# A change to a kernel

A Trainium2 kernel in raw Bass. Each change is traced through the code before it is run; then its result is given, and at the end why.

## The inputs

The reference program's inputs, by name, type and shape:

~~~text
L0_attn_hidden_states: float32 [8, 512, 128]
L0_attn_Wq: float32 [128, 128]
L0_attn_Wk: float32 [128, 128]
L0_attn_Wv: float32 [128, 128]
L0_attn_Wg: float32 [128, 128]
L0_attn_Wo: float32 [128, 128]
L0_attn_lepe_w: float32 [128, 1, 5]
L0_attn_lepe_b: float32 [128]
L0_ffn_shared_gate: float32 [256, 128]
L0_ffn_shared_up: float32 [256, 128]
L0_ffn_shared_down: float32 [128, 256]
L0_ffn_gate_w: float32 [8, 128, 256]
L0_ffn_up_w: float32 [8, 128, 256]
L0_ffn_down_w: float32 [8, 256, 128]
L0_ffn_router_w: float32 [8, 128]
L0_ffn_routing_bias: float32 [8]
~~~

## The kernel

This version passes the check below. Parts that the changes do not touch are left out, as marked.

~~~python
from contextlib import ExitStack
import numpy as np
import concourse.bass as bass
from concourse import mybir
P = 128
ALU = mybir.AluOpType
ACT = mybir.ActivationFunctionType
AX = mybir.AxisListType
F32 = mybir.dt.float32
F32R = mybir.dt.float32r
BF16 = mybir.dt.bfloat16
I32 = mybir.dt.int32
B, S, D = 8, 512, 128
T = S // P
NH, DK = 8, 16
E = 8
I = 256
HALVES = I // P
GU = 2 * I
EW = 2 * GU + I
TAPS = 5
PAD = TAPS // 2
VW = D + 2
EPS = 1e-5
LN_LINKS = 3
ROUTE_LINKS = 15
PLACE_LINKS = 6
NA = 5
GROUPS = (((1,0),(1,1),),((1,2),(1,3),(1,4),),((1,5),(1,6),(1,7),),((3,0),(3,1),),((3,2),(3,3),(3,4),),((3,5),(3,6),),((3,7),),)
NG = len(GROUPS)
XT, XB, HB, YB, GB, YG, ROOMS, POOL = 6, 5, 4, 3, 3, 3, 2, 4
PACE, HOP, NEAR = 160, 14, 10
HOP_PE, ADDRESS = 20, 11
LOADED, COLD = 4, 340
WARM = 20
LETTERS = "".join(chr(c) for c in range(35, 126) if c not in (39, 92))
URGENCY = (
# ... lines 38 to 55 left out
BLANK = 2 * T * D
def blocks(g):
    return 2 * T * len(GROUPS[g]) + E - 1
def pairs(g):
    return (blocks(g) + 1) // 2
def width(g, n):
    return min(2, blocks(g) - 2 * n)
def tiles(g):
    return T * len(GROUPS[g])
ROOM = max(blocks(g) for g in range(NG)) * P
LOADS = ([(("x", 0), 256, 1), (("squares",), 128, 1), (("router",), 4, 1), (("x", 1), 256, 1), (("tables",), 52, 1),
# ... lines 67 to 69 left out
def group_of(l, b):
    return next(g for g, members in enumerate(GROUPS) if (l, b) in members)
class Plan:
    def __init__(self):
        self.ops, self.line = {}, {}
        self.pair, self.first_pair = [], {}
        for g in range(NG):
            self.first_pair[g] = len(self.pair)
            self.pair += [(g, n) for n in range(pairs(g))]
        self.describe()
        self.search()
    UNORDERED = ("front", "silu", "hid", "sdown", "add", "out", "scatter", "gather")
    def op(self, key, engine, length, *needs, lands=0):
        needs = [n for n in needs if n]
        if engine and key[0] not in self.UNORDERED:
            line = key[:2] if len(key) > 2 and key[0] != "tap" else key[:1]
            if line in self.line:
                needs.append(self.line[line])
            self.line[line] = key
        self.ops[key] = (engine, length, needs, lands)
    def describe(self):
        op = self.op
        at, channel = 72, 0
        for key, kb, transfers in LOADS:
# ... lines 94 to 130 left out
            free += tuple(("scatter", g, n) for n in range(2 * tiles(g)))
# ... lines 132 to 139 left out
    def shared(self, l, b):
        op = self.op
        for half in range(HALVES):
            u = ("S", l, b, half)
            first = ("logits", l, b) if half == 0 else ("front", ("S", l, b, 0), 0)
            self.unit(u, ("lo", l, b), ("cut_shared_lo",), first)
            self.gated(u)
        op(("sdown", l, b), "PE", 182, ("hid", ("S", l, b, 1)))
        op(("add", l, b, "shared"), "DVE", 60, ("sdown", l, b))
    def unit(self, u, *needs, halves=2):
        if halves == 2:
            self.op(("front", u, 1), "PE", 73, *needs)
            needs = (("front", u, 1),)
        self.op(("front", u, 0), "PE", 73, *needs)
    def gated(self, u):
        self.op(("silu", u), "ACT", 50, ("front", u, 0))
        self.op(("hid", u), "DVE", 60, ("silu", u))
# ... lines 157 to 184 left out
    def experts(self, g):
        op = self.op
        done = [("store", self.first_pair[g] + n) for n in range(pairs(g))]
        for l, b in GROUPS[g]:
            for n in range(2 * T):
                op(("gather", l, b, n), "POOL", 126, *done, lands=200)
                done = [("gather", l, b, n)]
            op(("add", l, b, "first"), "DVE", 106, ("gather", l, b, 2 * T - 1), ("weigh", g))
            op(("add", l, b, "second"), "DVE", 106, ("add", l, b, "first"))
    def routed(self, r, g, n):
        op, u = self.op, ("R", r)
        def back(name, steps, *more):
            return (name, r - steps, *more) if r >= steps else None
        scattered = [("scatter", g, m) for m in range(2 * tiles(g))] if n == 0 else [("load", r - 1)]
# ... lines 199 to 214 left out
        def last(name):
            return (name, b - 1) if b else None
# ... lines 217 to 247 left out
    HELD = {"turn": "lo", "logits": "bias", "count": "based", "kv": "mask", "den": "invert", "spread": "rden_bc", "num": "attend", "project": "attended",
            "pair_turn": "pair_lo", "hidden_turn": "hT_copy", "down": "y_copy", "sdown": "add"}
    BETWEEN = ("pair_turn", "hidden_turn", "down", "regs", "pair_hi", "pair_lo", "silu", "hid", "hT_copy", "y_copy",
# ... lines 251 to 285 left out
    ROUTING = ("clamp", "sigmoid", "inverse", "probs", "best", "second", "choose", "count", "based", "place", "table",
               "weigh")
    def freed(self, n):
        u = self.units[n]
        if u[0] == "R":
            return ("hid", u), ("hid", u)
        if u[0] == "S":
            return ("hid", u), ("hid", u)
        b = u[1]
        return {"Q": (("q_cos", b), ("q_sin", b)), "VG": (("vT", b), ("og", b)), "KV": (("v_tok", b), ("v_tok", b))}[u[2]]
    def hop(self, key):
        return HOP_PE if self.ops[key][0] == "PE" else HOP
    def family(self, key):
        return (key[0], *key[1][0:3]) if key[0] in ("front", "silu", "hid") else key[0:3]
    def search(self):
        serial = {key: n for n, key in enumerate(self.ops)}
        families = list(dict.fromkeys(self.family(key) for key, o in self.ops.items() if o[0]))
        shift = {f: (LETTERS.index(c) - 44) / 10 for f, c in zip(families, URGENCY, strict=True)}
        self.schedule({key: (self.urgency(key) + shift[self.family(key)], self.stage(key), serial[key])
                       for key, o in self.ops.items() if o[0]})
    def schedule(self, rank):
# ... lines 307 to 321 left out
        for key, o in ops.items():
# ... lines 323 to 326 left out
        def finish(key):
            for user in users.get(key, ()):
                missing[user] -= 1
                if missing[user] == 0:
                    admit(user)
        def admit(key):
            engine, length, needs, lands = ops[key]
            t = 0
            for n in needs:
                o = ops[n]
                t = max(t, end[n] + (o[3] + self.hop(n) if o[0] != engine else 6))
            if engine is None:
                start[key], end[key] = 0, 0
                finish(key)
            else:
                ready_at[key] = t
                waiting.add(key)
        def after(key):
            return end[key] + ops[key][3] + self.hop(key) if key in end else None
# ... lines 346 to 384 left out
        def settle(key, t):
            name = key[0]
            if name == "front" and (key[2] == 1 or (*key[0:2], 1) not in ops):
                self.units.append(key[1])
                if key[1][0] in "RS":
                    self.hidden.append(key[1])
            if name in count:
                count[name] += 1
            if name == "sdown":
                self.shared_order.append(key[1:3])
            if name in self.HELD:
                i = min((i for i in range(POOL) if not bank[i] or after(bank[i]) is not None),
# ... lines 397 to 400 left out
            if name == "hi":
# ... lines 402 to 407 left out
                xt[i] = ("front", ("A", b, "VG") if l == 2 else ("S", l, b, 1), 0)
            if name == "gather" and key[3] == 0:
                i = min((i for i in range(YG) if not yg[i] or after(yg[i]) is not None),
                        key=lambda i: after(yg[i]) if yg[i] else 0)
# ... lines 412 to 414 left out
        for key in list(ops):
            if missing[key] == 0 and key not in end and key not in waiting:
                admit(key)
        while waiting:
            near = {}
            for key in waiting:
# ... lines 421 to 424 left out
                t = max(t, ready_at[key], free[engine])
                if key[0] in ("scatter", "gather"):
                    t = max(t, last_move + PACE)
                near.setdefault(engine, []).append((t, key))
            best = None
            for engine, candidates in near.items():
# ... lines 431 to 446 left out
            free[engine] = end[key]
            if key[0] in ("scatter", "gather"):
                last_move = t
            self.order[engine].append(key)
            finish(key)
        return True
    def through(self, key):
        t = self.start[key]
        return tuple(sum(1 for u in self.units if self.end.get(("front", u, j), t) + HOP <= t) for j in (1, 0))
def build(nc, x, wq, wqp, wk, wv, wg, wo, lepe_w, lepe_b, sgate, sup, sdown, gate_w, up_w, down_w,
          router, cos_f, sin_f, cos_t, sin_t, blockmask, headmask, tables, squares, out):
    plan = Plan()
# ... lines 459 to 463 left out
    with ExitStack() as ctx:
        def sb(name, shape, dt=F32):
            return ctx.enter_context(nc.sbuf_tensor(name, shape, dt))
        def ps(name, shape=(P, 512)):
            return ctx.enter_context(nc.psum_tensor(name, list(shape), F32))
        def sem(name):
            return ctx.enter_context(nc.semaphore(name))
# ... lines 471 to 480 left out
        QQ, KV, VG = slice(0, 2 * D), slice(2 * D, 4 * D), slice(3 * D, 5 * D)
# ... lines 482 to 486 left out
        NBMAX = ROOM // P
# ... lines 488 to 494 left out
        X = sb("X", [P, B, T, D])
        xn = sb("xn", [P, B, T, D])
        xt_hi = [sb(f"xt_hi{i}", [P, S], F32R) for i in range(XT)]
        xt_lo = [sb(f"xt_lo{i}", [P, S], F32R) for i in range(XT)]
# ... lines 499 to 501 left out
        minus_half = sb("minus_half", [P, T])
        groups = range(NG)
        wsel = [sb(f"wsel{g}", [P, 2, tiles(g)]) for g in groups]
        onehot = [sb(f"onehot{g}", [P, 2, tiles(g), E]) for g in groups]
        chosen = [sb(f"chosen{g}", [P, tiles(g) + 1, E], BF16) for g in groups]
        places = [sb(f"places{g}", [P, 2, tiles(g)], I32) for g in groups]
        offsets = [sb(f"offsets{g}", [P, blocks(g)], I32) for g in groups]
        TMAX = max(tiles(g) for g in groups)
        L_of = [sb(f"L{i}", [P, TMAX, E]) for i in range(2)]
        L = [L_of[g % 2][:, 0:tiles(g)] for g in groups]
# ... lines 512 to 537 left out
        sorted_rows = [nc.dram_tensor(f"x_sorted{i}", [ROOM, D], F32).ap() for i in range(ROOMS)]
        x_sorted = [sorted_rows[g % ROOMS][0:blocks(g) * P] for g in groups]
        y_sorted = [nc.dram_tensor(f"y_sorted{g}", [blocks(g) * P, D], F32).ap() for g in groups]
        x_loaded = [sem(f"x_loaded{b}") for b in range(B)]
# ... lines 542 to 550 left out
        earlier_done, half_set, ones_set, pads_set = sem("earlier_done"), sem("half_set"), sem("ones_set"), sem("pads_set")
        half_ready, gu_ready, silu_done, h_done = sem("half_ready"), sem("gu_ready"), sem("silu_done"), sem("h_done")
        xb_loaded = [sem(f"xb_loaded{i}") for i in range(XB)]
        y_stored = [sem(f"y_stored{i}") for i in range(YB)]
# ... lines 555 to 560 left out
        xn_done = {l: sem(f"xn_done{l}") for l in (1, 2, 3)}
        xnT_ready = {l: sem(f"xnT_ready{l}") for l in (1, 2, 3)}
        xt_hi_done = {l: sem(f"xt_hi_done{l}") for l in (1, 2, 3)}
        xt_lo_done = {l: sem(f"xt_lo_done{l}") for l in (1, 2, 3)}
        logits_ready = {l: sem(f"logits_ready{l}") for l in (1, 3)}
        bias_link = {l: sem(f"bias_link{l}") for l in (1, 3)}
        logits_read = {l: sem(f"logits_read{l}") for l in (1, 3)}
        clamped = sem("clamped")
        sig_done = sem("sig_done")
        route_link = sem("route_link")
        chosen_done = sem("chosen_done")
        weigh_link = sem("weigh_link")
        counts_ready = sem("counts_ready")
        counts_read = sem("counts_read")
        place_link = sem("place_link")
        pick_link = sem("pick_link")
        places_done = sem("places_done")
        offsets_done = sem("offsets_done")
        scattered = [sem(f"scattered{g}") for g in groups]
        gathered = [sem(f"gathered{b}") for b in range(B)]
        q_cos_done, q_sin_done, q_rot_done = sem("q_cos_done"), sem("q_sin_done"), sem("q_rot_done")
        k_copied, k_link, k_rot_done = sem("k_copied"), sem("k_link"), sem("k_rot_done")
        vT_done, v_tok_done, og_done = sem("vT_done"), sem("v_tok_done"), sem("og_done")
        kv_ready, kv_bd_done, den_ready, den_link = sem("kv_ready"), sem("kv_bd_done"), sem("den_ready"), sem("den_link")
        rden_done, widened, rbc_ready, rbc_done = (sem(n) for n in ("rden_done", "widened", "rbc_ready", "rbc_done"))
        conv0_done, conv_link, num_ready, att_done = sem("conv0_done"), sem("conv_link"), sem("num_ready"), sem("att_done")
        o_sum_done, oT_done, proj_ready = sem("o_sum_done"), sem("oT_done"), sem("proj_ready")
        stored = sem("stored")
        def wait(eng, s, value):
            if value > 0:
                eng.wait_ge(s, value)
        class Once:
            def __init__(self, eng):
                self.eng, self.reached = eng, {}
            def wait_ge(self, s, value):
                if value > self.reached.get(s, 0):
                    self.reached[s] = value
                    self.eng.wait_ge(s, value)
        def update(l, b, step):
            if step == "attention":
                return 4
            done = sorted(("first", "second", "shared"), key=lambda s: plan.start["add", l, b, s])
            return (0 if l == 1 else 4) + done.index(step) + 1
        def freed(n):
            u = units[n]
            if u[0] == "R":
                return (h_done, nth_hidden[u] + 1), (h_done, nth_hidden[u] + 1)
            if u[0] == "S":
                return (h_done, nth_hidden[u] + 1), (h_done, nth_hidden[u] + 1)
            b = u[1]
            return {"Q": ((q_cos_done, b + 1), (q_sin_done, b + 1)), "VG": ((vT_done, b + 1), (og_done, b + 1)),
                    "KV": ((v_tok_done, b + 1), (v_tok_done, b + 1))}[u[2]]
        def bank(u):
            return gu[nth_unit[u] % 2]
        def misc(*key):
            return pool_ps[plan.misc[key]]
        def run(engine, stages):
            for name, *key in plan.order[engine]:
                stages[name](*key)
        block = ctx.enter_context(nc.Block())
        aw_raw, router_raw = raw_attn[:, 0:NA * D], raw_attn[:, NA * D:]
        @block.sync
        def _(sp):
            once = Once(sp)
            def load_x(b):
                sp.dma_start(X[:, b], x[b].rearrange("(t p) d -> p t d", p=P)).then_inc(x_loaded[b], 16)
            def load(r):
                g, n = plan.pair[r]
                if n == 0:
                    once.wait_ge(scattered[g], 16 * 2 * tiles(g))
                wait(once, xbt_ready, r - XB + 1)
                k = width(g, n)
                sp.dma_start(xb[r % XB][:, 0:k], x_sorted[g][2 * n * P:(2 * n + k) * P].rearrange(
                    "(j p) d -> p j d", p=P)).then_inc(xb_loaded[r % XB], 16)
            def store(r):
                g, n = plan.pair[r]
                once.wait_ge(y_copied, r + 1)
                k = width(g, n)
                sp.dma_start(y_sorted[g][2 * n * P:(2 * n + k) * P].rearrange("(j p) d -> p j d", p=P),
                             ys[r % YB][:, 0:k]).then_inc(y_stored[r % YB], 16)
            def store_out(b):
                once.wait_ge(updated[b], 7)
                sp.dma_start(out[b].rearrange("(t p) d -> p t d", p=P), X[:, b]).then_inc(stored, 16)
            def blank(i):
                if i == 0:
                    once.wait_ge(zero_set, 1)
                zeros = yg[YG - 1][:].rearrange("p k t d -> p (k t d)")
                rows = sorted_rows[i].rearrange("(p n) d -> p (n d)", p=P)
                for at in range(0, ROOM, BLANK):
                    n = min(BLANK, ROOM - at)
                    sp.dma_start(rows[:, at:at + n], zeros[:, 0:n]).then_inc(blanked[i], 16)
# ... lines 652 to 684 left out
        def _(pe):
            once = Once(pe)
            held = {}
            def take(bank, done, value):
                if bank in held:
                    once.wait_ge(*held[bank])
                held[bank] = (done, value)
            def product3(dst, w_h, w_l, m_h, m_l, start, stop):
                pe.matmul(dst, w_h, m_h, start=start, stop=False)
                pe.matmul(dst, w_l, m_h, start=False, stop=False)
                return pe.matmul(dst, w_h, m_l, start=False, stop=stop)
            expert = {}
            def find_experts(r):
                g, n = plan.pair[r]
                if n == 0:
                    once.wait_ge(offsets_done, g + 1)
                end = min(n + LOADED, pairs(g))
                _, found = nc.values_load_multi_w_load_instructions(
                    offsets[g][0:1, 2 * n:min(2 * end, blocks(g))], engines=[mybir.EngineType.PE],
                    min_val=0, max_val=(E - 1) * EW, skip_runtime_bounds_check_because=(
                        "the first of the E bases is zero, so of E bases 1 to E lie at or under a block's first row"))
                for i in range(end - n):
                    expert[r + i] = found[2 * i:2 * i + 2]
            def pair_turn(r):
                once.wait_ge(xb_loaded[r % XB], 16 * (r // XB + 1))
                m = plan.misc["pair_turn", r]
                take(m, xbt_lo_done, r + 1)
                for j in range(width(*plan.pair[r])):
                    mm = pe.transpose(pool_ps[m][:, j * P:(j + 1) * P], xb[r % XB][:, j], ident)
                mm.then_inc(xbt_ready, 1)
            def front(u, j):
# ... lines 716 to 718 left out
                if u[0] == "R":
# ... lines 720 to 723 left out
                    at, v = slice(j * P, (j + 1) * P), expert[r][j]
                    hi = w_flat[:, bass.ds(v, GU)].bitcast(F32R)
                    lo = w_flat[:, bass.ds(v + GU, GU)].bitcast(F32R)
                    pe.matmul(dst[:, j], xbt_hi[r % 2][:, at], hi, start=True, stop=False)
                    pe.matmul(dst[:, j], xbt_lo[r % 2][:, at], hi, start=False, stop=False)
# ... lines 729 to 737 left out
                else:
# ... lines 739 to 748 left out
                    else:
                        base_col = (QQ if which == "Q" else VG).start
                        at = slice(base_col + j * D, base_col + (j + 1) * D)
                        mm = product3(dst[:, j], aw_hi[:, at], aw_lo[:, at], m_hi[:], m_lo[:], True, True)
                mm.then_inc(gu_ready if j == 0 else half_ready, 1)
            def hidden_turn(r):
                n = nth_hidden["R", r]
                once.wait_ge(h_done, n + 1)
                m = plan.misc["hidden_turn", r]
                take(m, hT_done, r + 1)
                for q in range(HALVES * width(*plan.pair[r])):
                    mm = pe.transpose(pool_ps[m][:, q * P:(q + 1) * P], hs[n % HB][:, q * P:(q + 1) * P], ident)
                mm.then_inc(hT_ready, 1)
            def down(r):
                once.wait_ge(hT_done, r + 1)
                m = plan.misc["down", r]
                take(m, y_copied, r + 1)
                dst = pool_ps[m]
                for j in range(width(*plan.pair[r])):
                    for half in range(HALVES):
                        at = (2 * j + half) * P
                        mm = pe.matmul(dst[:, j * D:(j + 1) * D], hT[r % 2][:, at:at + P],
                                       w_flat[:, bass.ds(expert[r][j] + 2 * GU + half * D, D)],
                                       start=half == 0, stop=half == 1)
                mm.then_inc(y_ready, 1)
            def shared_down(l, b):
                once.wait_ge(h_done, nth_hidden["S", l, b, 1] + 1)
                m = plan.misc["sdown", l, b]
                take(m, updated[b], update(l, b, "shared"))
                for t in range(T):
                    for half in range(HALVES):
                        n = nth_hidden["S", l, b, half]
                        mm = pe.matmul(pool_ps[m][:, t * D:(t + 1) * D], hs[n % HB][:, t * P:(t + 1) * P],
                                       swd[:, half * D:(half + 1) * D], start=half == 0, stop=half == 1)
                mm.then_inc(shared_ready, 1)
            def multiply_ones(m, n):
                for _ in range(n):
                    pe.matmul(pool_ps[m][:].rearrange("p (t n) -> p t n", t=T), ones_bf[:],
                              ones_bf[:].rearrange("p (o n) -> p o n", o=1).to_broadcast([P, T, P]), start=True, stop=True)
            def xn_turn(l, b):
                once.wait_ge(xn_done[l], b + 1)
                once.wait_ge(squares_loaded, 16)
                m = plan.misc["turn", l, b]
                take(m, xt_lo_done[l], b + 1)
                for t in range(T):
                    mm = pe.transpose(pool_ps[m][:, t * P:(t + 1) * P], xn[:, b, t], ident)
                mm.then_inc(xnT_ready[l], 1)
                if (l, b) == (1, 0):
                    multiply_ones((m + 1) % POOL, WARM // 2)
# ... lines 798 to 810 left out
            def count(g):
# ... lines 812 to 815 left out
                take(m, counts_read, g + 1)
                dst, n, c = pool_ps[m], tiles(g), chosen[g]
                pe.matmul(dst[:, 0:(n + 1) * E], earlier_bf[:], c[:].rearrange("p t e -> p (t e)"),
                          start=True, stop=False)
# ... lines 820 to 823 left out
            def kv(b):
                once.wait_ge(k_rot_done, b + 1)
                once.wait_ge(v_tok_done, b + 1)
                m = plan.misc["kv", b]
                take(m, kv_bd_done, b + 1)
                for t in range(T):
                    mm = pe.matmul(pool_ps[m][:, 0:VW], k_rot[:, t, :], v_tok[:, t, :], start=t == 0, stop=t == T - 1)
                mm.then_inc(kv_ready, 1)
            def denominators(b):
                once.wait_ge(kv_bd_done, b + 1)
                once.wait_ge(q_rot_done, b + 1)
                m = plan.misc["den", b]
                take(m, den_link, b + 1)
                for t in range(T):
                    mm = pe.matmul(pool_ps[m][:, t * NH:(t + 1) * NH], q_rot[:, t * P:(t + 1) * P], ks_bd[:],
                                   start=True, stop=True)
                mm.then_inc(den_ready, 1)
            def spread(b):
                once.wait_ge(widened, b + 1)
                m = plan.misc["spread", b]
                take(m, rbc_done, b + 1)
                wide = rden_wide[:].rearrange("p n d -> p (n d)")
                for t in range(T):
                    mm = pe.transpose(pool_ps[m][:, t * P:(t + 1) * P], wide[:, t * P:(t + 1) * P], ident)
                mm.then_inc(rbc_ready, 1)
            def numerators(b):
                once.wait_ge(kv_bd_done, b + 1)
                once.wait_ge(q_rot_done, b + 1)
                m = plan.misc["num", b]
                take(m, att_done, b + 1)
                pe.matmul(pool_ps[m][:], kv_bd[:], q_rot, start=True, stop=True).then_inc(num_ready, 1)
            def out_project(b):
                once.wait_ge(oT_done, b + 1)
                m = plan.misc["project", b]
                take(m, updated[b], 4)
                for t in range(T):
                    mm = pe.matmul(pool_ps[m][:, t * D:(t + 1) * D], oT[:, t * P:(t + 1) * P], wo_sb[:],
                                   start=True, stop=True)
                mm.then_inc(proj_ready, 1)
# ... lines 863 to 869 left out
        def _(act):
            once = Once(act)
            def copy(dst, src, ready, value, done, *free):
                once.wait_ge(ready, value)
                for s, n in free:
                    wait(once, s, n)
                nc.scalar.activation(dst, src, ACT.Copy).then_inc(done, 1)
            def y_copy(r):
                once.wait_ge(y_ready, r + 1)
                wait(once, y_stored[r % YB], 16 * (r // YB))
                n = width(*plan.pair[r]) * D
                nc.scalar.activation(ys[r % YB][:].rearrange("p j d -> p (j d)")[:, 0:n], misc("down", r)[:, 0:n],
                                     ACT.Copy).then_inc(y_copied, 1)
            def pair_hi(r):
                once.wait_ge(xbt_ready, r + 1)
                if r >= 2:
                    once.wait_ge(gu_ready, nth_unit["R", r - 2] + 1)
                n = width(*plan.pair[r]) * P
                nc.scalar.activation(xbt_hi[r % 2][:, 0:n], misc("pair_turn", r)[:, 0:n], ACT.Copy).then_inc(xbt_hi_done, 1)
            def silu(u):
                n = nth_hidden[u]
                once.wait_ge(gu_ready, nth_unit[u] + 1)
                wait(once, h_done, n - GB + 1)
                if u[0] == "R":
                    k = width(*plan.pair[u[1]])
                    src, dst = bank(u)[:, 0:k, 0:I], gs[n % GB][:].rearrange("p (j i) -> p j i", j=2)[:, 0:k]
                else:
                    src, dst = bank(u)[:, 0], gs[n % GB][:]
                nc.scalar.activation(dst, src, ACT.Silu).then_inc(silu_done, 1)
            def hT_copy(r):
                once.wait_ge(hT_ready, r + 1)
                wait(once, y_ready, r - 1)
                n = width(*plan.pair[r]) * I
                nc.scalar.activation(hT[r % 2][:, 0:n], misc("hidden_turn", r)[:, 0:n], ACT.Copy).then_inc(hT_done, 1)
            def round_xn(l, b):
                free = ()
                if plan.xt_before[l, b]:
                    free = ((gu_ready, nth_unit[plan.xt_before[l, b]] + 1),)
                copy(xt_hi[plan.xt_of[l, b]][:], misc("turn", l, b)[:], xnT_ready[l], b + 1, xt_hi_done[l], *free)
            def normalize(l, b, part):
                if part == 0:
                    once.wait_ge(shift_done[l], b + 1)
                    if l > 1:
                        once.wait_ge(xnT_ready[l - 1], b + 1)
                    if l == 2:
                        g = group_of(1, b)
                        once.wait_ge(scattered[g], 16 * 2 * tiles(g))
                for t in (2 * part, 2 * part + 1):
                    ins = nc.scalar.activation(xn[:, b, t], X[:, b, t], ACT.Identity, bias=shifts[:, l, b, t:t + 1],
                                               scale=rstd[:, l, b, t:t + 1])
                if part == 1:
                    ins.then_inc(xn_done[l], 1)
            def sigmoids(g):
                n = tiles(g)
                once.wait_ge(clamped, g + 1)
                nc.scalar.activation(pt[:, 0, 0:n], neg[:, 0:n], ACT.Silu)
                nc.scalar.activation(pt[:, 1, 0:n], pos[:, 0:n], ACT.Tanh, scale=0.5).then_inc(sig_done, 1)
            def keys(b):
                u = ("A", b, "KV")
                copy(k_tok, bank(u).rearrange("p j (t w d) -> p (j t) w d", t=2, w=2)[:, :, 0], gu_ready,
                     nth_unit[u] + 1, k_copied, (k_link, 2 * b), (w_lo_done, E))
            def values(b):
                u = ("A", b, "KV")
                copy(v_tok[:, :, 0:D], bank(u).rearrange("p j (t w d) -> p (j t) w d", t=2, w=2)[:, :, 1], gu_ready,
                     nth_unit[u] + 1, v_tok_done, (kv_ready, b), (pads_set, 1))
            def values_T(b):
                u = ("A", b, "VG")
                once.wait_ge(gu_ready, nth_unit[u] + 1)
                wait(once, conv_link, 4 * (b - 1))
                wait(once, att_done, b - 1)
                once.wait_ge(pads_set, 1)
                nc.scalar.activation(vT[b % 2][:, PAD:PAD + S], bank(u)[:, 0], ACT.Copy,
                                     accum_out=vsum[b % 2][:]).then_inc(vT_done, 1)
            def out_gate(b):
                u = ("A", b, "VG")
                copy(ogate[b % 2][:], bank(u)[:, 1], gu_ready, nth_unit[u] + 1, og_done, (oT_done, b - 1))
            def first_tap(b):
                once.wait_ge(vT_done, b + 1)
                wait(once, o_sum_done, b)
                if b == 0:
                    once.wait_ge(const_loaded, 144)
                nc.scalar.activation(conv, vT[b % 2][:, 0:S], ACT.Identity, bias=tap_bias[:, 0:1],
                                     scale=taps[:, 0:1]).then_inc(conv0_done, 1)
            def widen(b):
                copy(rden_wide[:], rden[:].rearrange("p (n o) -> p n o", o=1).to_broadcast([P, T * NH, DK]), rden_done,
                     b + 1, widened, (rbc_ready, b))
            def spread_rden(b):
                copy(rden_bc, misc("spread", b)[:], rbc_ready, b + 1, rbc_done, (att_done, b), (shared_lo_done, 1))
            def cut_weights(e):
                once.wait_ge(w_loaded[e // 2], 64)
                nc.scalar.activation(w[:, e, 0:GU].bitcast(F32R), raw[:, e], ACT.Copy).then_inc(w_hi_done, 1)
            def cut_router():
                once.wait_ge(router_loaded, 16)
                nc.scalar.activation(router_cut[:, 0], router_raw, ACT.Copy).then_inc(router_hi_done, 1)
            def cut_shared():
                once.wait_ge(shared_loaded, 48)
                nc.scalar.activation(sw_hi[:], raw[:, E], ACT.Copy).then_inc(shared_hi_done, 1)
            def cut_earlier():
                once.wait_ge(squares_loaded, 16)
                nc.scalar.activation(earlier_bf[:], earlier_raw, ACT.Copy).then_inc(earlier_done, 1)
            def cut_attn():
                once.wait_ge(attn_loaded, 80)
                nc.scalar.activation(aw_hi[:], aw_raw, ACT.Copy).then_inc(attn_hi_done, 1)
            run("ACT", {"cut_router": cut_router, "cut_shared": cut_shared, "cut_earlier": cut_earlier,
                        "cut_w": cut_weights, "cut_attn": cut_attn, "norm": normalize, "hi": round_xn,
                        "sigmoid": sigmoids, "pair_hi": pair_hi, "silu": silu, "hT_copy": hT_copy, "y_copy": y_copy,
                        "k_tok": keys, "v_tok": values, "vT": values_T, "og": out_gate, "conv0": first_tap,
                        "widen": widen, "rden_bc": spread_rden})
        @block.gpsimd
        def _(pool):
            once = Once(pool)
            def root(l, b):
                once.wait_ge(ln_link[l], (b + 1) * LN_LINKS)
                nc.gpsimd.tensor_tensor(rstd[:, l, b], ve[:, l, b], minus_half[:], ALU.pow).then_inc(rstd_done[l], 1)
            def pace(*key):
                half_through, through = plan.through(key)
                wait(once, half_ready, half_through)
                wait(once, gu_ready, through)
            def scatter(g, n):
                t, k = n // 2, n % 2
                l, b = GROUPS[g][t // T]
                once.wait_ge(xn_done[l], b + 1)
                once.wait_ge(places_done, g + 1)
                if n == 0 and g < ROOMS:
                    once.wait_ge(blanked[g], 16 * -(-ROOM // BLANK))
                if n == 0 and g >= ROOMS:
                    once.wait_ge(xbt_ready, first_pair[g - ROOMS] + pairs(g - ROOMS))
                pace("scatter", g, n)
                nc.gpsimd.indirect_dma_start(
                    x_sorted[g], bass.IndirectOffsetOnAxis(places[g][:, k, t:t + 1], 0),
                    xn[:, b, t % T], None).then_inc(scattered[g], 16)
            def gather(l, b, n):
                g = group_of(l, b)
                k, t = n // T, n % T
                slot = plan.yg_of[l, b]
                if n == 0:
                    last = first_pair[g] + pairs(g) - 1
                    for i in range(YB):
                        once.wait_ge(y_stored[i], 16 * ((last - i) // YB + 1))
                    old = plan.yg_before[l, b]
                    if old:
                        once.wait_ge(updated[old[1]], update(*old, "second"))
                    elif slot == YG - 1:
                        for i in range(ROOMS):
                            once.wait_ge(blanked[i], 16 * -(-ROOM // BLANK))
                at = GROUPS[g].index((l, b)) * T + t
                pace("gather", l, b, n)
                nc.gpsimd.indirect_dma_start(
                    yg[slot][:, k, t], None, y_sorted[g],
                    bass.IndirectOffsetOnAxis(places[g][:, k, at:at + 1], 0)).then_inc(gathered[b], 16)
            nc.gpsimd.memset(ones_bf[:], 1.0).then_inc(ones_set, 1)
            nc.gpsimd.memset(minus_half[:], -0.5).then_inc(half_set, 1)
            nc.gpsimd.memset(yg[YG - 1][:], 0.0).then_inc(zero_set, 1)
            nc.gpsimd.memset(vT[0][:], 0.0)
            nc.gpsimd.memset(vT[1][:], 0.0)
            nc.gpsimd.memset(v_tok[:], 1.0).then_inc(pads_set, 1)
            once.wait_ge(half_set, 1)
            run("POOL", {"root": root, "scatter": scatter, "gather": gather})
        @block.vector
        def _(dve):
            once = Once(dve)
            v = nc.vector
            def link(s, n):
                wait(once, s, n)
            def pair_lo(r):
                once.wait_ge(xbt_hi_done, r + 1)
                if r >= 2:
                    once.wait_ge(gu_ready, nth_unit["R", r - 2] + 1)
                n = width(*plan.pair[r]) * P
                v.tensor_tensor(xbt_lo[r % 2][:, 0:n], misc("pair_turn", r)[:, 0:n], xbt_hi[r % 2][:, 0:n].bitcast(F32),
                                ALU.subtract).then_inc(xbt_lo_done, 1)
# ... lines 1041 to 1049 left out
                if u[0] == "R":
                    k = width(*plan.pair[u[1]])
                    v.tensor_tensor(hs[n % HB][:].rearrange("p (j i) -> p j i", j=2)[:, 0:k],
                                    gs[n % GB][:].rearrange("p (j i) -> p j i", j=2)[:, 0:k], bank(u)[:, 0:k, I:GU],
                                    ALU.mult).then_inc(h_done, 1)
                else:
                    v.tensor_tensor(hs[n % HB][:], gs[n % GB][:], bank(u)[:, 1], ALU.mult).then_inc(h_done, 1)
            def flat(ap):
                return ap.rearrange("p t d -> p (t d)")
            def add(l, b, step):
                if step == "shared":
                    once.wait_ge(shared_ready, nth_shared[l, b] + 1)
                    wait(once, updated[b], update(l, b, "shared") - 1)
                    v.scalar_tensor_tensor(out=flat(X[:, b]), in0=misc("sdown", l, b)[:], scalar=0.5, in1=flat(X[:, b]),
                                           op0=ALU.mult, op1=ALU.add).then_inc(updated[b], 1)
                    return
                g, k = group_of(l, b), ("first", "second").index(step)
                if k == 0:
                    once.wait_ge(gathered[b], 16 * 2 * T * (1 if l == 1 else 2))
                    once.wait_ge(weigh_link, 3 * (g + 1))
                wait(once, updated[b], update(l, b, step) - 1)
                at = GROUPS[g].index((l, b)) * T
                for t in range(T):
                    ins = v.scalar_tensor_tensor(out=X[:, b, t], in0=yg[plan.yg_of[l, b]][:, k, t],
                                                 scalar=wsel[g][:, k, at + t:at + t + 1], in1=X[:, b, t],
                                                 op0=ALU.mult, op1=ALU.add)
                ins.then_inc(updated[b], 1)
            def bn_stats(l, b):
                if l == 1:
                    once.wait_ge(x_loaded[b], 16)
                else:
                    once.wait_ge(updated[b], 3 if l == 2 else 4)
                for t in range(T):
                    ins = v.bn_stats(stats[:, l, t], X[:, b, t, :])
                ins.then_inc(ln_link[l], 1)
            def moments(l, b):
                m = mv[:, l, b]
                once.wait_ge(ln_link[l], b * LN_LINKS + 1)
                for t in range(T):
                    ins = v.bn_aggr(m[:, t, :], stats[:, l, t])
                ins.then_inc(ln_link[l], 1)
                once.wait_ge(ln_link[l], b * LN_LINKS + 2)
                v.tensor_scalar(ve[:, l, b], m[:, :, 1], EPS, None, ALU.add).then_inc(ln_link[l], 1)
            def shift(l, b):
                once.wait_ge(rstd_done[l], b + 1)
                v.scalar_tensor_tensor(out=shifts[:, l, b], in0=mv[:, l, b, :, 0], scalar=-1.0, in1=rstd[:, l, b],
                                       op0=ALU.mult, op1=ALU.mult).then_inc(shift_done[l], 1)
            def cut_xn(l, b):
                once.wait_ge(xt_hi_done[l], b + 1)
                i = plan.xt_of[l, b]
                if plan.xt_before[l, b]:
                    once.wait_ge(gu_ready, nth_unit[plan.xt_before[l, b]] + 1)
                v.tensor_tensor(xt_lo[i][:], misc("turn", l, b)[:], xt_hi[i][:].bitcast(F32),
                                ALU.subtract).then_inc(xt_lo_done[l], 1)
            def biased(l, b):
                g = group_of(l, b)
                t0 = GROUPS[g].index((l, b)) * T
                halves = misc("logits", l, b)[:, 0:2 * T * E].rearrange("p (t r e) -> p t r e", t=T, r=2)
                rows = L[g][:, t0:t0 + T]
                once.wait_ge(logits_ready[l], b + 1)
                once.wait_ge(tables_loaded, 16)
                v.tensor_tensor(rows, halves[:, :, 0],
                                rbias_sb.rearrange("p (o e) -> p o e", o=1).to_broadcast([P, T, E]),
                                ALU.add).then_inc(bias_link[l], 1)
                once.wait_ge(bias_link[l], b + 1)
                v.tensor_tensor(rows, rows, halves[:, :, 1], ALU.add).then_inc(logits_read[l], 1)
            def each_tile(ap, n):
                return ap.rearrange("p (t o) -> p t o", o=1).to_broadcast([P, n, E])
            def each_expert(ap, n):
                return ap.rearrange("p (o e) -> p o e", o=1).to_broadcast([P, n, E])
            def clamp(g):
                n = tiles(g)
                for l, b in GROUPS[g]:
                    once.wait_ge(logits_read[l], b + 1)
                v.tensor_scalar(neg[:, 0:n], L[g], -1.0, None, ALU.min)
                v.tensor_scalar(pos[:, 0:n], L[g], -1.0, None, ALU.max).then_inc(clamped, 1)
            def inverse(g):
                n = tiles(g)
                once.wait_ge(clamped, g + 1)
                v.reciprocal(pt[:, 2, 0:n], neg[:, 0:n]).then_inc(route_link, 1)
            def probabilities(g):
                n, at, s = tiles(g), g * ROUTE_LINKS, route_link
                once.wait_ge(sig_done, g + 1)
                link(s, at + 1)
# ... lines 1134 to 1142 left out
            def best(g, k):
                n, at, s = tiles(g), g * ROUTE_LINKS + 4 + 6 * k, route_link
                src, rise = (pr, rest)[k][:, 0:n], each_expert(rising_sb, n)
                if k == 1:
# ... lines 1147 to 1159 left out
            def choose(g):
                n = tiles(g)
                once.wait_ge(route_link, (g + 1) * ROUTE_LINKS)
                v.memset(chosen[g][:, n], 0.0)
                v.tensor_tensor(chosen[g][:, 0:n], onehot[g][:, 0], onehot[g][:, 1],
                                ALU.add).then_inc(chosen_done, 1)
            def weigh(g):
                n, s = tiles(g), weigh_link
                once.wait_ge(route_link, g * ROUTE_LINKS + 11)
                v.tensor_tensor(psum2[:, 0:n], m_top[:, 0, 0:n], m_top[:, 1, 0:n], ALU.add).then_inc(s, 1)
                link(s, 3 * g + 1)
                v.reciprocal(psum2[:, 0:n], psum2[:, 0:n]).then_inc(s, 1)
                link(s, 3 * g + 2)
                v.scalar_tensor_tensor(out=wsel[g][:], in0=m_top[:, :, 0:n], scalar=0.5,
                                       in1=psum2[:, 0:n].rearrange("p (o t) -> p o t", o=1).to_broadcast([P, 2, n]),
                                       op0=ALU.mult, op1=ALU.mult).then_inc(s, 1)
            def based(g):
                n, at, s = tiles(g), g * PLACE_LINKS, place_link
                counts = misc("count", g)[:, 0:(n + 1) * E].rearrange("p (t e) -> p t e", e=E)
                once.wait_ge(counts_ready, g + 1)
# ... lines 1180 to 1190 left out
            def place(g):
                n, s = tiles(g), pick_link
                once.wait_ge(counts_read, g + 1)
                v.tensor_tensor(sel_f[:, :, 0:n], onehot[g][:],
                                place_f[:, 0:n].rearrange("p (o t) e -> p o t e", o=1).to_broadcast([P, 2, n, E]),
                                ALU.mult).then_inc(s, 1)
                link(s, 2 * g + 1)
                v.tensor_reduce(spot_f[:, :, 0:n], sel_f[:, :, 0:n], AX.X, ALU.add).then_inc(s, 1)
                link(s, 2 * g + 2)
                v.tensor_copy(places[g][:], spot_f[:, :, 0:n]).then_inc(places_done, 1)
            def table(g):
                nb, at, s = blocks(g), g * PLACE_LINKS, place_link
                link(s, at + 4)
                v.tensor_tensor(reached[:, 0:nb], each_tile(rows_sb[:, 0:nb], nb), each_expert(base[:], nb),
                                ALU.is_ge).then_inc(s, 1)
                link(s, at + 5)
                v.tensor_reduce(nexp[:, 0:nb], reached[:, 0:nb], AX.X, ALU.add).then_inc(s, 1)
                link(s, at + 6)
                v.tensor_scalar(offsets[g][:], nexp[:, 0:nb], -1.0, float(EW), ALU.add,
                                ALU.mult).then_inc(offsets_done, 1)
            def q_cos(b):
                u = ("A", b, "Q")
                once.wait_ge(gu_ready, nth_unit[u] + 1)
                wait(once, q_rot_done, b)
                if b == 0:
                    once.wait_ge(const_loaded, 144)
                    once.wait_ge(w_lo_done, E)
                v.tensor_tensor(qc, bank(u)[:, 0], cosf[:], ALU.mult).then_inc(q_cos_done, 1)
            def q_sin(b):
                u = ("A", b, "Q")
                once.wait_ge(gu_ready, nth_unit[u] + 1)
                wait(once, q_rot_done, b)
                if b == 0:
                    once.wait_ge(const_loaded, 144)
                    once.wait_ge(w_lo_done, E)
                v.tensor_tensor(qs, bank(u)[:, 1], sinf[:], ALU.mult).then_inc(q_sin_done, 1)
            def add_tap(b, j):
                if j == 1:
                    once.wait_ge(conv0_done, b + 1)
                else:
                    once.wait_ge(conv_link, (TAPS - 1) * b + j - 1)
                v.scalar_tensor_tensor(out=conv, in0=vT[b % 2][:, j:j + S], scalar=taps[:, j:j + 1], in1=conv,
                                       op0=ALU.mult, op1=ALU.add).then_inc(conv_link, 1)
            half = DK // 2
            def heads(ap, a, b):
                return ap.rearrange("p t (h d) -> p t h d", h=NH)[:, :, :, a:b]
            def angles(ap, a, b):
                return ap[:].rearrange("p t (o d) -> p t o d", o=1)[:, :, :, a:b].to_broadcast([P, T, NH, b - a])
            def rope_cos(b):
                once.wait_ge(k_copied, b + 1)
                wait(once, kv_ready, b)
                v.tensor_tensor(heads(k_rot[:], 0, DK), heads(k_tok, 0, DK), angles(cost, 0, DK), ALU.mult)
            def rope_sin(b):
                v.tensor_tensor(heads(ks_, 0, half), heads(k_tok, half, DK), angles(sint, 0, half),
                                        ALU.mult).then_inc(k_link, 1)
                v.tensor_tensor(heads(ks_, half, DK), heads(k_tok, 0, half), angles(sint, half, DK),
                                        ALU.mult).then_inc(k_link, 1)
            def rope_add(b):
                once.wait_ge(k_link, 2 * b + 2)
                v.tensor_tensor(k_rot[:], k_rot[:], ks_, ALU.add).then_inc(k_rot_done, 1)
            def add_q(b):
                once.wait_ge(q_cos_done, b + 1)
                once.wait_ge(q_sin_done, b + 1)
                wait(once, num_ready, b)
                v.tensor_tensor(q_rot, qc, qs, ALU.add).then_inc(q_rot_done, 1)
            def cut_weights(e):
                once.wait_ge(w_hi_done, e + 1)
                v.tensor_tensor(w[:, e, GU:2 * GU].bitcast(F32R), raw[:, e], w[:, e, 0:GU],
                                        ALU.subtract).then_inc(w_lo_done, 1)
            def mask_kv(b):
                src = misc("kv", b)
                once.wait_ge(kv_ready, b + 1)
                wait(once, num_ready, b)
                v.tensor_tensor(kv_bd[:], src[:, 0:D], bmask[:], ALU.mult)
                v.tensor_scalar(ks_bd[:], hmask[:], src[:, D:D + 1], None, ALU.mult).then_inc(kv_bd_done, 1)
            def invert(b):
                once.wait_ge(den_ready, b + 1)
                v.tensor_scalar(den[:], misc("den", b)[:, 0:T * NH], float(S), None, ALU.add).then_inc(den_link, 1)
                once.wait_ge(den_link, b + 1)
                wait(once, widened, b)
                v.reciprocal(rden[:], den[:]).then_inc(rden_done, 1)
            def attend(b):
                once.wait_ge(num_ready, b + 1)
                once.wait_ge(rbc_done, b + 1)
                once.wait_ge(vT_done, b + 1)
                wait(once, oT_done, b)
                v.scalar_tensor_tensor(out=att, in0=misc("num", b)[:], scalar=vsum[b % 2][:, 0:1], in1=rden_bc,
                                       op0=ALU.add, op1=ALU.mult).then_inc(att_done, 1)
            def apply_gate(b):
                once.wait_ge(att_done, b + 1)
                once.wait_ge(conv_link, 4 * b + 4)
                v.tensor_tensor(att, att, conv, ALU.add).then_inc(o_sum_done, 1)
                once.wait_ge(o_sum_done, b + 1)
                once.wait_ge(og_done, b + 1)
                wait(once, proj_ready, b)
                v.tensor_tensor(oT, att, ogate[b % 2][:], ALU.mult).then_inc(oT_done, 1)
            def add_attention(b):
                once.wait_ge(proj_ready, b + 1)
                once.wait_ge(updated[b], 3)
                v.tensor_tensor(flat(X[:, b]), misc("project", b)[:], flat(X[:, b]), ALU.add).then_inc(updated[b], 1)
            def cut_router():
                once.wait_ge(router_hi_done, 1)
                v.tensor_tensor(router_cut[:, 1], router_raw, router_cut[:, 0].bitcast(F32),
                                ALU.subtract).then_inc(router_lo_done, 1)
            def cut_shared():
                once.wait_ge(shared_hi_done, 1)
                v.tensor_tensor(sw_lo[:], raw[:, E], sw_hi[:].bitcast(F32), ALU.subtract).then_inc(shared_lo_done, 1)
            def cut_attn():
                once.wait_ge(attn_hi_done, 1)
                v.tensor_tensor(aw_lo[:], aw_raw, aw_hi[:].bitcast(F32), ALU.subtract).then_inc(attn_lo_done, 1)
# ... lines 1301 to 1309 left out
def shape_constants():
# ... lines 1311 to 1318 left out
    return {
        "cos_f": np.ascontiguousarray(np.tile(cos, (1, NH)).T), "sin_f": np.ascontiguousarray(np.tile(sin, (1, NH)).T),
# ... lines 1321 to 1328 left out
def kernel(**inputs):
# ... lines 1330 to 1346 left out
    for name, array in arrays.items():
        named[f"{name}_dram"] = np.ascontiguousarray(array)
        args[name] = nc.dram_tensor(f"{name}_dram", array.shape, F32, kind="ExternalInput").ap()
    args["out"] = nc.dram_tensor("out_dram", [B, S, D], F32, kind="ExternalOutput").ap()
# ... lines 1351 to 1354 left out
~~~

## The check

Each version is built for the chip and then run in the instruction-level simulator with its race detector on. The run must end, and the outputs must be finite and agree with the reference within bounds. A version can fail by a data race, a semaphore race, a deadlock, NaN or inf, wrong values, a read of memory that it has not written, or a refusal by the build. The simulator fills memory that was never written with NaN and refuses most reads of bytes that still belong to an earlier tile. The race detector takes semaphore waits and drains, with what follows from them, as order. Queue order serves between TensorE's matmuls and transposes, except in the row-tile case below; on another engine it does not order a compute instruction's write after an earlier compute instruction's read, whatever the distance. It also counts as data races, when nothing orders them, two engines on one PSUM bank and 32-partition quadrant, reads included; two matmuls from different row tiles of one tiling mode into one bank and quadrant; and two Pool instructions in which different Q7 cores both read or both write the same 16 partitions, the cores being counted from each operand's start partition. A wait on an engine's compute instruction covers its earlier compute instructions. Most reads of SBUF or PSUM bytes last written under another tensor's name are refused, padding included.

## Change 1, to the kernel above

~~~diff
--- before.py
+++ after.py
@@ -981,10 +981,11 @@
             def root(l, b):
                 once.wait_ge(ln_link[l], (b + 1) * LN_LINKS)
                 nc.gpsimd.tensor_tensor(rstd[:, l, b], ve[:, l, b], minus_half[:], ALU.pow).then_inc(rstd_done[l], 1)
-            def pace(*key):
-                half_through, through = plan.through(key)
-                wait(once, half_ready, half_through)
-                wait(once, gu_ready, through)
+            under_way = []
+            def two_under_way(landed, value):
+                if len(under_way) == 2:
+                    once.wait_ge(*under_way.pop(0))
+                under_way.append((landed, value))
             def scatter(g, n):
                 t, k = n // 2, n % 2
                 l, b = GROUPS[g][t // T]
@@ -994,7 +995,7 @@
                     once.wait_ge(blanked[g], 16 * -(-ROOM // BLANK))
                 if n == 0 and g >= ROOMS:
                     once.wait_ge(xbt_ready, first_pair[g - ROOMS] + pairs(g - ROOMS))
-                pace("scatter", g, n)
+                two_under_way(scattered[g], 16 * (n + 1))
                 nc.gpsimd.indirect_dma_start(
                     x_sorted[g], bass.IndirectOffsetOnAxis(places[g][:, k, t:t + 1], 0),
                     xn[:, b, t % T], None).then_inc(scattered[g], 16)
@@ -1013,7 +1014,7 @@
                         for i in range(ROOMS):
                             once.wait_ge(blanked[i], 16 * -(-ROOM // BLANK))
                 at = GROUPS[g].index((l, b)) * T + t
-                pace("gather", l, b, n)
+                two_under_way(gathered[b], 16 * (n + 1 + (0 if l == 1 else 2 * T)))
                 nc.gpsimd.indirect_dma_start(
                     yg[slot][:, k, t], None, y_sorted[g],
                     bass.IndirectOffsetOnAxis(places[g][:, k, at:at + 1], 0)).then_inc(gathered[b], 16)
~~~

### Trace

1. The diff, hunk by hunk.
 - Hunk 1 removes `pace`, and with it Pool's waits on `half_ready` and `gu_ready`. It adds the Python list `under_way` and `two_under_way(landed, value)`.
 - Hunk 2, in `scatter`: `pace("scatter", g, n)` becomes `two_under_way(scattered[g], 16 * (n + 1))`. It touches semaphore `scattered[g]`.
 - Hunk 3, in `gather`: `pace` becomes `two_under_way(gathered[b], 16 * (n + 1 + (0 if l == 1 else 2 * T)))`. It touches `gathered[b]`.
 - No buffer, bank, shape or operand changes.

2. Is any data order lost with `pace`? The accesses concerned are those of the indirect DMAs.
 - The scatter reads `xn[:, b, t % T]`, covered by `once.wait_ge(xn_done[l], b + 1)`. It reads `places[g]`, covered by `places_done`.
 - It writes `x_sorted[g]`. For g below ROOMS = 2 the `blanked[g]` wait covers the zeros. For later groups `once.wait_ge(xbt_ready, first_pair[g - ROOMS] + pairs(g - ROOMS))` shows that every load of the room's former group has been transposed.
 - The later overwrite of `xn` at l = 2 is held by `once.wait_ge(scattered[g], 16 * 2 * tiles(g))` in `normalize`.
 None of these relied on `gu_ready` or `half_ready`.

3. The gather's side. It reads `y_sorted[g]` after the loop `once.wait_ge(y_stored[i], 16 * ((last - i) // YB + 1))` over i = 0, 1, 2. It writes `yg[slot]` after `updated[old[1]]` has counted the former user's second add. When the slot is YG - 1 with no former user, it writes after both `blanked` semaphores, since the blanking DMAs read that tile. So `pace` carried timing here, and its removal opens no data access among the printed lines.

4. `pace` also held Pool back behind TensorE. Could Pool running earlier disturb another count? `root` has its own wait, `ln_link[l]` at (b + 1) * 3, and it stays in the same place in Pool's stream. Nothing else on Pool names the two removed semaphores.

5. The first trips of the new helper, with g = 0: GROUPS[0] has two members, tiles(0) = 8, so there are 16 scatters, n = 0 to 15. `scatter` puts its first-use wait under `n == 0`, so n = 0 is meant to come first. The full ordering needs are in left-out lines; ascending order is taken below.
 - n = 0: the list is empty, no wait; (scattered[0], 16) is appended; the DMA is issued and will add 16.
 - n = 1: length 1, no wait; (scattered[0], 32) is appended; the second DMA is issued and adds 16 to the same semaphore.
 - n = 2: length 2, so (scattered[0], 16) is popped and Pool executes `wait_ge(scattered[0], 16)`. DMAs 0 and 1 may both be in flight.
 Which increments can bring the semaphore to 16?

6. Nothing between the issue of DMA 0 and that of DMA 1 waits for DMA 0. For n = 1 the waits `xn_done`, `places_done` are already reached, and the helper adds none. The Trainium skill's page on DMA bandwidth and descriptors says that a transfer's increment consists of single additions from engines that finish independently, and that with two DMAs in flight on one semaphore a wait for the earlier one's multiple of 16 can pass early, because the later one's completions fill the count. It asks for one semaphore per in-flight slot. Here DMA 0 could supply 10 and DMA 1 six. Being on one Pool queue gives no completion order, by the same page. The value 16 can therefore be met by different increments.

7. A middle trip: n = 9. After n = 8 the list holds the entries of DMAs 7 and 8, with values 128 and 144. At n = 9 the popped pair is (scattered[0], 128). DMAs 0 to 8 have been issued, 144 increments in all, and 128 is wanted. The previous wait, 112 at n = 8, was already ambiguous in the same way, so it does not even establish that DMAs 0 to 6 have landed. The ambiguity is present at every trip from n = 2 on.

8. The last trip and the turn to another kind. At n = 15 the popped value is 224, with 240 issued. The list then holds 240 and 256. The next Pool move pops 240 while all 256 have been issued: ambiguous again. The one after pops 256, which is the total for that semaphore, so it needs every increment and is sound. Interleaving scatters and gathers of different semaphores could make a particular wait harmless. Yet the printed gather chain `done = [("gather", l, b, n)]` orders the eight gathers of one (l, b). Where three stand next to each other, `gathered[b]` is awaited at 16 with 32 issued.

9. Does the l = 3 offset in hunk 3 miscount? For l = 3, n = 0 the value is 16 * 9 = 144: eight gathers of l = 1 gave 128, plus this one. For n = 7 it is 256, equal to the add's `16 * 2 * T * 2`. The arithmetic agrees; only the intermediate values are ambiguous.

10. Can the new waits deadlock? Each awaited value is at most what Pool has already issued on that semaphore if moves go in ascending n; DMAs do not wait on semaphores themselves, so they complete. `Once` skips only values already reached. An out-of-order scatter stream could ask for more than was issued, but its order rests on `describe` and `schedule`, left out in part. No hang follows from the printed lines.

11. Does the early passing of the wait damage data? The wait guards no buffer; it only limits how many moves are under way. Consumers use full totals: `load` and `normalize` wait 16 * 2 * tiles(g), and `add` waits 128 or 256. At l = 1 the value 128 for `gathered[b]` is the whole of what was issued by then, since l = 3 gathers depend on later updates of `X[:, b]`. Numbers would stay right. The check nevertheless counts a wait that different increments can meet as a fault in itself.

12. How do the unchanged DMA waits compare? `xb_loaded[r % XB]` and `y_stored[r % YB]` are split by slot, with reuse held by `xbt_ready` and `y_copied`; `const_loaded` at 144 and `blanked` are awaited once at their totals. In the printed code no other wait asks for part of a count with two transfers open.

13. Weighing. Data order survives, values would be right, no hang shows. The fault met first is `wait_ge(scattered[0], 16)` before the third scatter, with DMAs 0 and 1 unordered on the same semaphore. It recurs nearly throughout. What remains open is whether the detector takes completions of one Pool queue as ordered; the skill's account says they are not. The forecast is a semaphore race on `scattered[0]`.

Verdict before the run: it fails with a semaphore race (chance of passing: 17 in 100).

### Result

The version failed with a semaphore race.

~~~text
SemaphoreRace: Pool (I-9252) waits for semaphore $199 scattered0 >= 16, which can be met by Pool (I-9246) (incremented it to 16) and also by Pool (I-9249) (incremented it to 32): on hardware the wait may pass after either.
~~~

## Why change 1 failed

Another version passed the same check. Against the failing version:

~~~diff
--- before.py
+++ after.py
@@ -576,8 +576,8 @@
         pick_link = sem("pick_link")
         places_done = sem("places_done")
         offsets_done = sem("offsets_done")
-        scattered = [sem(f"scattered{g}") for g in groups]
-        gathered = [sem(f"gathered{b}") for b in range(B)]
+        scattered = [[sem(f"scattered{g}_{i}") for i in range(2)] for g in groups]
+        gathered = [[sem(f"gathered{b}_{i}") for i in range(2)] for b in range(B)]
         q_cos_done, q_sin_done, q_rot_done = sem("q_cos_done"), sem("q_sin_done"), sem("q_rot_done")
         k_copied, k_link, k_rot_done = sem("k_copied"), sem("k_link"), sem("k_rot_done")
         vT_done, v_tok_done, og_done = sem("vT_done"), sem("v_tok_done"), sem("og_done")
@@ -627,7 +627,8 @@
             def load(r):
                 g, n = plan.pair[r]
                 if n == 0:
-                    once.wait_ge(scattered[g], 16 * 2 * tiles(g))
+                    for i in range(2):
+                        once.wait_ge(scattered[g][i], 16 * tiles(g))
                 wait(once, xbt_ready, r - XB + 1)
                 k = width(g, n)
                 sp.dma_start(xb[r % XB][:, 0:k], x_sorted[g][2 * n * P:(2 * n + k) * P].rearrange(
@@ -913,7 +914,8 @@
                         once.wait_ge(xnT_ready[l - 1], b + 1)
                     if l == 2:
                         g = group_of(1, b)
-                        once.wait_ge(scattered[g], 16 * 2 * tiles(g))
+                        for i in range(2):
+                            once.wait_ge(scattered[g][i], 16 * tiles(g))
                 for t in (2 * part, 2 * part + 1):
                     ins = nc.scalar.activation(xn[:, b, t], X[:, b, t], ACT.Identity, bias=shifts[:, l, b, t:t + 1],
                                                scale=rstd[:, l, b, t:t + 1])
@@ -995,10 +997,10 @@
                     once.wait_ge(blanked[g], 16 * -(-ROOM // BLANK))
                 if n == 0 and g >= ROOMS:
                     once.wait_ge(xbt_ready, first_pair[g - ROOMS] + pairs(g - ROOMS))
-                two_under_way(scattered[g], 16 * (n + 1))
+                two_under_way(scattered[g][n % 2], 16 * (n // 2 + 1))
                 nc.gpsimd.indirect_dma_start(
                     x_sorted[g], bass.IndirectOffsetOnAxis(places[g][:, k, t:t + 1], 0),
-                    xn[:, b, t % T], None).then_inc(scattered[g], 16)
+                    xn[:, b, t % T], None).then_inc(scattered[g][n % 2], 16)
             def gather(l, b, n):
                 g = group_of(l, b)
                 k, t = n // T, n % T
@@ -1014,10 +1016,10 @@
                         for i in range(ROOMS):
                             once.wait_ge(blanked[i], 16 * -(-ROOM // BLANK))
                 at = GROUPS[g].index((l, b)) * T + t
-                two_under_way(gathered[b], 16 * (n + 1 + (0 if l == 1 else 2 * T)))
+                two_under_way(gathered[b][n % 2], 16 * (n // 2 + 1 + (0 if l == 1 else T)))
                 nc.gpsimd.indirect_dma_start(
                     yg[slot][:, k, t], None, y_sorted[g],
-                    bass.IndirectOffsetOnAxis(places[g][:, k, at:at + 1], 0)).then_inc(gathered[b], 16)
+                    bass.IndirectOffsetOnAxis(places[g][:, k, at:at + 1], 0)).then_inc(gathered[b][n % 2], 16)
             nc.gpsimd.memset(ones_bf[:], 1.0).then_inc(ones_set, 1)
             nc.gpsimd.memset(minus_half[:], -0.5).then_inc(half_set, 1)
             nc.gpsimd.memset(yg[YG - 1][:], 0.0).then_inc(zero_set, 1)
@@ -1066,7 +1068,8 @@
                     return
                 g, k = group_of(l, b), ("first", "second").index(step)
                 if k == 0:
-                    once.wait_ge(gathered[b], 16 * 2 * T * (1 if l == 1 else 2))
+                    for i in range(2):
+                        once.wait_ge(gathered[b][i], 16 * T * (1 if l == 1 else 2))
                     once.wait_ge(weigh_link, 3 * (g + 1))
                 wait(once, updated[b], update(l, b, step) - 1)
                 at = GROUPS[g].index((l, b)) * T
~~~

`two_under_way(scattered[g], 16 * (n + 1))` lets two scatters run before it waits for the older one, yet both add to the same `scattered[g]`. For g = 0, scatter 0 queues the value 16 and scatter 1 queues 32. Before scatter 2, Pool pops the first pair and waits for `scattered0 >= 16`, with 32 increments issued. Pool (I-9246) or Pool (I-9249) can meet that wait, as the message says.

The deciding rule is in both the message and the Trainium skill's DMA page. Two DMAs in flight on one semaphore can fill each other's count.

The repair gives each parity its own semaphore. When scatter n + 2 is about to issue, `scattered[g][n % 2]` has been issued exactly 16 * (n // 2 + 1), so the wait needs every increment. The gathers change the same way, with offset T = 4 per parity. The consumers then wait for both halves, at `16 * tiles(g)` or, in `add`, at `16 * T` for l = 1 and twice that for l = 3. This cures the ambiguity.

On a chip the wait could really pass early and more than two moves could be under way. But it guards no buffer, and `load`, `normalize` and `add` wait for full totals, so the printed code shows no wrong data (not run).

The passing kernel's `pace` waited only on compute semaphores and never on a partial DMA count.

The trace in hindsight. The forecast was right. Steps 5 and 6 decided it, and their pair is the message's: the wait for 16 before scatter 2, with 32 issued. The recounts of steps 7 and 8 (128 of 144, 224 of 240, 240 of 256) hold.

Step 12 is false where it says "`const_loaded` at 144 and `blanked` are awaited once": `const_loaded` is awaited on two engines, in `first_tap` on ACT and in `q_cos` and `q_sin` on DVE. `blanked` is named in both `scatter` and `gather`, though Pool's `once` issues each of its waits only once. The loads behind 144 are left out too.

Steps 5 and 10 assumed ascending scatters from left-out lines. The message's rise to 16 and then 32 fits this. The result settles step 13's doubt for this wait: the detector does not take the increments of these two Pool DMAs on `scattered[0]` as ordered by their queue.

To carry over. When a change throttles DMAs by waiting for the oldest of several in flight, check that the awaited value equals everything issued so far on that semaphore, or that each increment beyond it is ordered after those the wait counts; if a later DMA adds to it too, ordered neither after the wait nor after the counted increments, the wait is ambiguous even though it guards no data.
